# A change to a kernel

A Trainium2 kernel in raw Bass. Each change is traced through the code before it is run; then its result is given, and at the end why.

## The inputs

From the reference program:

~~~python
kernel_name = 'mk_adaln_ffn_d1_seqx_r4_7d5846'
~~~

The reference program's inputs, by name, type and shape:

~~~text
x: float32 [64, 64, 1024]
cond_128: float32 [64, 128]
L0_cond_W0: float32 [128, 128]
L0_cond_b0: float32 [128]
L0_cond_W1: float32 [128, 128]
L0_cond_b1: float32 [128]
L0_cond_W2: float32 [128, 8]
L0_cond_b2: float32 [8]
L0_cond_weight: float32 [8, 64, 64, 1]
L0_cond_bias_k: float32 [8, 64]
L0_ffn_weight: float32 [1024, 1024]
L0_ffn_bias: float32 [1024]
L0_ffn_lora_A: float32 [3, 16, 1024]
L0_ffn_lora_B: float32 [3, 1024, 16]
L0_ffn_lora_start_indices: int32 [4]
~~~

## The kernel

This version passes the check below. Parts that the changes do not touch are left out, as marked.

~~~python
from contextlib import ExitStack
import concourse.bass as bass
from concourse import mybir
BATCH = 64
CHAN = 64
HID = 1024
EMB = 128
NMIX = 8
NLORA = 3
RANK = 16
P = 128
SLOTS = P // CHAN
TILES = BATCH // SLOTS
PAIRS = TILES // 2
KC = HID // P
LR = NLORA * RANK
COLS = HID + LR
HK = KC // 2
HC = COLS // 2
PART = HC // 2
NPART = 2
XC = HK * P
A_AT = HC - LR
B11, B21, T2, T3, T1, B22, T4 = range(7)
NOPS = 7
# ... lines 26 to 28 left out
PLACE = {"A11": 0, "S1": 0, "A12": 1, "S4": 1, "S2": 2, "S3": 3, "A22": 4}
# ... lines 30 to 32 left out
FIRST_X = ((0, 0), (1, 0), (0, 1), (1, 1))
FIRST_PLACE = {(0, 0): 0, (0, 1): 1, (1, 1): 2, (1, 0): 3}
PLAIN = [(i, j, n) for n in range(2) for j in range(2) for i in range(2)]
B_BLOCKS = [(0, 0), (1, 0), (0, 1), (1, 1)]
PIECE_KC = 2
PIECES = [(b, c) for b in B_BLOCKS for c in range(0, HK, PIECE_KC)]
QUADS = ("11", "21", "12", "22")
HALF = 512
NH = HID // HALF
HALVES = [slice(h * HALF, (h + 1) * HALF) for h in range(NH)]
WARM = (20, 5, 5, 15)
SR = SLOTS * RANK
GROUPS = 3
LOW_T = SR
NCASE = NLORA + 1
MISC = GROUPS * SR
SUM_ROWS = GROUPS
BIAS = MISC + SLOTS * SUM_ROWS
UP_ROWS = BIAS + 2
TM_ROWS = BIAS - MISC
UP_DMAS = SLOTS * (GROUPS + 1) + 1
UP_W = LR * HID // P
BIAS_W = HID // P
FILL_W = RANK * HID // P
CONST_PARTS = {"batch_of_row": TILES, "slots": GROUPS * SLOTS, "parity": SLOTS, "batches": BATCH}
REP = P // NMIX
OSET = REP // SLOTS
OG = CHAN // OSET
COND_PARTS = {"cond": BATCH, "w0": P, "w1": P, "w2": NMIX, "b0": 1, "b1": 1}
WN = HID // P
WN_PLACES = 4
def adaln_ffn(nc, x, x_t, cond_pack, b2, mixw, bias_k, wa, up_b, b_rows, w_rows, a_rows, starts, consts, out):
# ... lines 65 to 70 left out
    up_dram = nc.dram_tensor("up_scratch", [GROUPS, NCASE * RANK, HID], F32, kind="Internal").ap()
    ws_dram = nc.dram_tensor("ws_scratch", [SUM_ROWS, NCASE, HID], F32, kind="Internal").ap()
    tm_dram = nc.dram_tensor("tm_scratch", [TM_ROWS, BATCH, CHAN], F32, kind="Internal").ap()
    bias_dram = nc.dram_tensor("bias_scratch", [2, HID], F32, kind="Internal").ap()
    ctx = ExitStack()
    with ctx:
        def sb(name, shape, dt=F32):
            return ctx.enter_context(nc.sbuf_tensor(name, shape, dt))
        def slab(name, size):
            sb(name, [P, size // 4])
            return nc.sbuf_base - size
        def at(name, shape, place, dt=F32):
            return nc.alloc_sbuf_tensor_at(name, shape, dt, offset=place)
        def ps(name, shape):
            return ctx.enter_context(nc.psum_tensor(name, shape, F32))
        def sem(name):
            return ctx.enter_context(nc.semaphore(name))
        wa_hi = sb("wa_hi", [P, NOPS, HK, HC], F32R)
        w_place = slab("w_slab", NOPS * HK * HC * 4)
        wa_lo = at("wa_lo", [P, NOPS, HK, HC], w_place, F32R)
# ... lines 91 to 101 stand in the diff
        cond_part, pos = {}, 0
        for name, width in COND_PARTS.items():
            cond_part[name] = cond_all[:, pos:pos + width]
            pos += width
        h1 = at("h1", [P, BATCH], u_place + 1344)
        h2 = at("h2", [P, BATCH], u_place + 1600)
        tm_sb = at("tm_sb", [BATCH, TM_ROWS, CHAN], u_place)
        att_rep = at("att_rep", [BATCH, REP, NMIX], u_place + 2048)
        att_diag = at("att_diag", [P, OSET, TILES], u_place + 2560)
        att_t = at("att_t", [NMIX, BATCH], u_place + 3584)
        bias_k_sb = at("bias_k_sb", [NMIX, CHAN], u_place + 3840)
        agg_b_hi = at("agg_b_hi", [BATCH, CHAN], u_place + 4096, F32R)
        agg_b_lo = at("agg_b_lo", [BATCH, CHAN], u_place + 4352)
# ... lines 115 to 131 stand in the diff
        p_sum = sb("p_sum", [P, RANK])
        b_cols = sb("b_cols", [P, WN, LR])
        b_red = sb("b_red", [P, WN, NLORA])
        ws_col = sb("ws_col", [P, NCASE, WN])
        ws_hi = sb("ws_hi", [NCASE * WN, P], F32R)
        ws_lo = sb("ws_lo", [NCASE * WN, P], F32R)
        a_sum = sb("a_sum", [LR, 1])
        a_rep = sb("a_rep", [LR, P])
# ... lines 140 to 162 left out
        case_i = sb("case_i", [P, BATCH], I32)
        group_a = ps("group_a", [P, NPART, HALF])
# ... lines 165 to 168 left out
        acc_a, acc_x = group_a[:, :, 0:PART], group_x[:, :, 0:PART]
        cond_ps = t_ps
        mix_ps = [spare_ps, *out_ps, spare_ps]
        abc_ps = out_ps[0][:, 0:LR]
        ws_ps = out_ps[1][0:NCASE * WN, 0:P]
# ... lines 174 to 179 stand in the diff
        cond_in = sem("cond_in")
        b2_in = sem("b2_in")
# ... lines 182 to 185 left out
        up_raw_in = sem("up_raw_in")
        b_cols_in = sem("b_cols_in")
        up_out = sem("up_out")
        ws_out = sem("ws_out")
        tm_out = sem("tm_out")
# ... lines 191 to 193 left out
        up_in = [sem(f"up_in{i}") for i in range(2)]
# ... lines 195 to 202 left out
        blk_cleared = sem("blk_cleared")
# ... lines 204 to 221 left out
        bounds_ready = sem("bounds_ready")
        masks_ready = sem("masks_ready")
# ... lines 224 to 230 stand in the diff
        abc_summed = sem("abc_summed")
        b_scaled = sem("b_scaled")
# ... lines 233 to 238 left out
        up_lo_ready = sem("up_lo_ready")
        x0_hi = sem("x0_hi")
        x0_lo = sem("x0_lo")
        w_hi_ready = sem("w_hi_ready")
        w_lo_ready = sem("w_lo_ready")
        w_sum_ready = sem("w_sum_ready")
        t_op_hi = [sem(f"t_op_hi{k}") for k in range(NOPS)]
        t_op_lo = [sem(f"t_op_lo{k}") for k in range(NOPS)]
        plain_done = sem("plain_done")
        xs_hi_ready = {name: sem(f"xs_hi_{name}") for name in PLACE}
        xs_lo_ready = {name: sem(f"xs_lo_{name}") for name in PLACE}
# ... lines 250 to 257 left out
        c21_made = sem("c21_made")
# ... lines 259 to 269 left out
        half_done = sem("half_done")
# ... lines 271 to 273 left out
        LAST = PAIRS - 1
        def is_pair(q, n):
            return isinstance(q, int) and q == n
# ... lines 277 to 281 left out
        def prod_by(q, name, part=NPART - 1):
# ... lines 283 to 289 left out
        def half_by(q, i, h):
            return q * 4 + (2 * i + h + 1)
# ... lines 292 to 295 left out
        def x_half(i, j):
            return raw[:, i, j * XC:(j + 1) * XC]
# ... lines 298 to 301 left out
        def _(sp):
# ... lines 303 to 305 left out
            def load_w(n):
                (j, half), c = PIECES[n]
                sp.dma_start(w_raw[:, RAW[j, half], c:c + PIECE_KC, :], wa[B_BLOCKS.index((j, half))][:, c:c + PIECE_KC, :]).then_inc(w_in[n], 16)
            def load_wn(n):
                place = n % WN_PLACES
                if n >= WN_PLACES:
                    sp.wait_ge(wn_summed, n - WN_PLACES + 1)
                if n == 0:
                    sp.dma_start(wn_sb[0:LR, 0, :], a_rows).then_inc(wn_in[0], 16)
                else:
                    sp.dma_start(wn_sb[:, place, :], w_rows[n - 1]).then_inc(wn_in[place], 16)
            def load_blk(j, i):
# ... lines 318 to 323 stand in the diff
                    for g in range(GROUPS):
                        lo = g * SR + slot * RANK
                        sp.dma_start(b_sel[lo:lo + RANK, i, :].bitcast(F32),
                                     up_dram[g, bass.ds(case * RANK, RANK), :]).then_inc(up_in[i], 16)
                    lo = MISC + slot * SUM_ROWS
                    sp.dma_start(b_sel[lo:lo + SUM_ROWS, i, :].bitcast(F32),
                                 ws_dram[:, bass.ds(case, 1), :].rearrange("g c o -> (g c) o")).then_inc(up_in[i], 16)
                sp.dma_start(t_parts[MISC:BIAS, i, :].bitcast(F32),
# ... lines 332 to 337 stand in the diff
            load_w(1)
            load_first(1)
            sp.dma_start(b2_sb[:], b2.to_broadcast([BATCH, NMIX])).then_inc(b2_in, 16)
            load_first(2)
            load_first(3)
            load_w(2)
            load_w(3)
# ... lines 345 to 362 stand in the diff
                rows = up_dram[g, :, :].rearrange("c o -> (c o)")
                sp.dma_start(rows[RANK * HID:].rearrange("(p f) -> p f", p=P), part[:, 0:UP_W].bitcast(F32)).then_inc(up_out, 16)
# ... lines 365 to 397 stand in the diff
            def reload_blk(q):
                sp.wait_ge(t_mixed, q * 2)
# ... lines 400 to 428 stand in the diff
                    sp.dma_start(out[TILES - 2 + i][:, HALVES[h]], xo[:, i, HALVES[h]]).then_inc(stored[i], 16)
            for i in range(2):
                sp.wait_ge(stored[i], 16 * (LAST + NH))
# ... lines 432 to 448 left out
        def _(act):
            def x_first_high(k):
                i, j = FIRST_X[k]
                act.wait_ge(x_first_in[k], 16)
                act.activation(xs[:, FIRST_PLACE[i, j], 0, :], x_half(i, j), ACT.Copy).then_inc(x0_hi, 1)
            def w_high(n):
                b, c = PIECES[n]
                act.wait_ge(w_in[n], 16)
# ... lines 457 to 468 stand in the diff
            def z_high(name, source):
                act.activation(quad(z_hi, name), source, ACT.Copy).then_inc(z_hi_ready[name], 1)
            def copy_p1(q):
                act.wait_ge(prods, prod_by(q, "P1"))
                if not is_pair(q, 1):
# ... lines 474 to 476 left out
            def z11_high(q):
                act.wait_ge(c11_made, q)
                act.wait_ge(half_done, half_by(q - 1, 0, 1))
                z_high("11", u[:, 1, :, :])
            def z12_high(q):
                act.wait_ge(c12_made, q)
# ... lines 483 to 489 stand in the diff
                z_high("21", u[:, 2, :, :])
            def blk_high(q, i):
                if not is_pair(q, 0):
                    act.wait_ge(half_done, half_by(q - 1, i, 1))
                act.wait_ge(blk_in[i], (q + 1) * 16 * SLOTS)
                act.activation(blk_hi[:, i, :], blk_f[:, i, :], ACT.Copy).then_inc(blk_hi_ready, 1)
            def t_high(q, i):
                act.wait_ge(t_mixed, tile_by(q, i))
                act.activation(t_parts[0:MISC, i, :], tile_ps[i][0:MISC, 0:P], ACT.Copy).then_inc(t_hi_ready, 1)
            def evict_mix(n):
# ... lines 500 to 506 stand in the diff
                if n == 0:
                    act.activation(wn_sb[0:LR, 0, :], wn_sb[0:LR, 0, :], ACT.Copy, accum_out=a_sum[:, 0:1]).then_inc(wn_summed, 1)
                else:
                    act.activation(wn_sb[:, place, :], wn_sb[:, place, :], ACT.Copy, accum_out=ws_col[:, 0, n - 1:n]).then_inc(wn_summed, 1)
            def tm_rows():
# ... lines 512 to 514 left out
                for n in range(SLOTS):
                    own, pos = const["parity"][0:BATCH, n:n + 1], n * SUM_ROWS
# ... lines 517 to 520 left out
            def plain_high(name, group, done):
                act.wait_ge(plain_done, done)
                z_high(name, group)
# ... lines 524 to 541 left out
            act.activation(att_t[:], cond_ps[0:NMIX, 192:192 + BATCH], ACT.Copy).then_inc(att_t_ready, 1)
            act.wait_ge(up_raw_in, 16)
            act.activation(up_hi[:], up_raw[:], ACT.Copy).then_inc(up_hi_ready, 1)
            w_high(4)
# ... lines 546 to 623 stand in the diff
            dve.memset(warm[:], 0.0).then_inc(warm_ready, 1)
            def x_first_low(k):
                i, j = FIRST_X[k]
                place = FIRST_PLACE[i, j]
                dve.wait_ge(x0_hi, k + 1)
                dve.tensor_tensor(xs[:, place, 1, :], x_half(i, j), xs[:, place, 0, :].bitcast(F32), ALU.subtract).then_inc(x0_lo, 1)
            def w_low(n):
                b, c = PIECES[n]
                part, k = (wa_hi, T3) if b == (0, 1) else (wa_lo, HI[b])
                dve.wait_ge(w_hi_ready, n + 1)
                dve.tensor_tensor(part[:, k, c:c + PIECE_KC, :], w_raw[:, RAW[b], c:c + PIECE_KC, :],
                                  wa_hi[:, HI[b], c:c + PIECE_KC, :].bitcast(F32), ALU.subtract).then_inc(w_lo_ready, 1)
            def w_sum(dst, a, b, before):
                if before:
                    dve.wait_ge(w_sum_ready, before)
# ... lines 639 to 648 stand in the diff
                    dve.tensor_tensor(x_half(1, 0), x_half(0, 0), x_half(1, 0), ALU.subtract).then_inc(s_made, 1)
                elif name == "S2":
                    dve.wait_ge(s_made, sum_by(q, "S3"))
                    dve.wait_ge(xs_lo_ready["A11"], q)
                    dve.tensor_tensor(x_half(0, 0), s1_raw[:], x_half(0, 0), ALU.subtract).then_inc(s_made, 1)
# ... lines 654 to 657 left out
            def left_low(q, name):
                place = PLACE[name]
                dve.wait_ge(xs_hi_ready[name], q)
                dve.tensor_tensor(xs[:, place, 1, :], left_raw(name), xs[:, place, 0, :].bitcast(F32),
                                  ALU.subtract).then_inc(xs_lo_ready[name], 1)
            def make_c11(q):
                dve.wait_ge(prods, prod_by(q, "P2"))
                dve.wait_ge(p1_copied, q)
                if not is_pair(q, 1):
                    dve.wait_ge(z_lo_ready["22"], q)
                dve.tensor_tensor(u[:, 1, :, :], acc_x, u[:, 0, :, :], ALU.add).then_inc(c11_made, 1)
            def make_u2(q):
                dve.wait_ge(prods, prod_by(q, "P6"))
                dve.wait_ge(c11_made, q)
                dve.tensor_tensor(u[:, 0, :, :], acc_a, u[:, 0, :, :], ALU.add).then_inc(u2_made, 1)
            def make_u3(q):
                dve.wait_ge(prods, prod_by(q, "P7"))
                dve.wait_ge(u2_made, q)
# ... lines 676 to 685 stand in the diff
                dve.wait_ge(prods, prod_by(q, "P3"))
                dve.wait_ge(u4_made, q)
                dve.tensor_tensor(u[:, 0, :, :], acc_x, u[:, 0, :, :], ALU.add).then_inc(c12_made, 1)
            def make_c21(q, part):
                dve.wait_ge(prods, prod_by(q, "P4", part))
                dve.tensor_tensor(u[:, 2, part, :], acc_a[:, part, :], u[:, 2, part, :], ALU.add).then_inc(c21_made, 1)
            def z_low(q, name, source):
                dve.wait_ge(z_hi_ready[name], q + 1)
                dve.tensor_tensor(quad(z_lo, name), source, quad(z_hi, name).bitcast(F32), ALU.subtract).then_inc(z_lo_ready[name], 1)
            def p_chain(q, i, order, source):
# ... lines 696 to 705 left out
            def blk_low(q, i):
                dve.wait_ge(blk_hi_ready, blk_by(q, i))
                dve.tensor_tensor(blk_lo[:, i, :], blk_f[:, i, :], blk_hi[:, i, :].bitcast(F32), ALU.subtract).then_inc(blk_lo_ready, 1)
            def t_low(q, i):
                dve.wait_ge(t_hi_ready, tile_by(q, i))
                low = slice(LOW_T, LOW_T + SR)
                dve.tensor_tensor(t_parts[low, i, :], tile_ps[i][low, 0:P], t_parts[low, i, :].bitcast(F32),
                                  ALU.subtract).then_inc(t_lo_ready, 1)
            def add_x(q, i, h):
# ... lines 715 to 725 stand in the diff
                dve.tensor_copy(starts_f[:], starts_i[:]).then_inc(starts_ready, 1)
                dve.wait_ge(starts_ready, 1)
# ... lines 728 to 734 left out
            def number_cases():
                batch = const["batches"]
                dve.tensor_scalar(case_f[:], batch, starts_f[:, 1:2], None, ALU.is_ge).then_inc(case_summed, 1)
                for n in range(2, NCASE):
                    dve.wait_ge(case_summed, n - 1)
                    dve.scalar_tensor_tensor(out=case_f[:], in0=batch, scalar=starts_f[:, n:n + 1], in1=case_f[:],
                                             op0=ALU.is_ge, op1=ALU.add).then_inc(case_summed, 1)
                dve.wait_ge(case_summed, NLORA)
                dve.tensor_copy(case_i[:], case_f[:]).then_inc(case_ready, 1)
# ... lines 744 to 775 left out
            for b in range(SLOTS):
                rows, groups = slice(b * CHAN, (b + 1) * CHAN), slice(b * OSET, (b + 1) * OSET)
                own = cond_ps[rows, 192:192 + BATCH].rearrange("p (t b) -> p b t", b=SLOTS)[:, b, :]
# ... lines 779 to 786 left out
            w_sum(T1, T3, T1, 0)
            dve.wait_ge(agg_b_hi_ready, 1)
# ... lines 789 to 823 stand in the diff
            def p_22(q):
                dve.wait_ge(c22_made, q)
                p_chain(q, 1, 0, u[:, 1, 1, PART - LR:PART])
# ... lines 827 to 904 stand in the diff
                for _ in range(n):
                    pe.matmul(spare_ps[:, 0:P], idle[:], idle[:], start=True, stop=True)
# ... lines 907 to 917 left out
            def plain(n):
                i, j, half = PLAIN[n]
                group = (group_a, group_x)[i]
                place = FIRST_PLACE[i, j]
# ... lines 922 to 926 left out
                lo = wa_hi[:, T3, :, :] if block_of == (0, 1) else wa_lo[:, HI[block_of], :, :]
                for c in range(HK):
                    if i == 0 and c % PIECE_KC == 0:
                        pe.wait_ge(w_lo_ready, PIECES.index((block_of, c)) + 1)
                    own = slice(c * P, (c + 1) * P)
                    for part in range(NPART):
                        cols = slice(part * PART, (part + 1) * PART)
                        for k, (x_part, w_part) in enumerate(((0, hi), (0, lo), (1, hi))):
                            mm = pe.matmul(group[:, part, 0:PART], xs[:, place, x_part, own], w_part[:, c, cols],
                                           start=(j == 0 and c == 0 and k == 0), stop=(j == 1 and c == HK - 1 and k == 2))
                mm.then_inc(plain_done, 1)
            def product(q, name, part):
                group = group_x if name in ("P2", "P7", "P3") else group_a
                left, op = LEFT[name], RIGHT[name]
                place = PLACE[left]
# ... lines 942 to 951 left out
                elif name == "P1":
                    pe.wait_ge(c21_made, q * NPART + (part + 1 - 2 * NPART) if part < NPART - 1 else (q - 1) * NPART)
                elif part == 0:
                    before = {"P2": (c12_made, q - 1), "P6": (p1_copied, q), "P7": (c11_made, q), "P5": (u2_made, q),
                              "P3": (u3_made, q), "P4": (c22_made, q)}[name]
                    pe.wait_ge(*before)
# ... lines 958 to 965 stand in the diff
                for name in names:
                    for part in range(NPART):
                        product(q, name, part)
            def mix_p(q, i):
                pe.wait_ge(p_ready[i], q + 1)
# ... lines 971 to 977 stand in the diff
            def mix_z(q, i, h):
# ... lines 979 to 1000 left out
            def mixing(n):
                if n == 0:
# ... lines 1003 to 1009 stand in the diff
                                   att_diag[:].rearrange("p o t -> p (o t)"), start=True, stop=True)
                mm.then_inc(mix_summed, 1)
# ... lines 1012 to 1022 left out
            plain(3)
            mixing(3)
# ... lines 1025 to 1063 stand in the diff
    from concourse.bass_utils import run_bass_kernel_spmd
    def layout(a, shape, axes):
# ... lines 1066 to 1102 left out
~~~

## The check

Each version is built for the chip and then run in the instruction-level simulator with its race detector on. The run must end, and the outputs must be finite and agree with the reference within bounds. A version can fail by a data race, a semaphore race, a deadlock, NaN or inf, wrong values, a read of memory that it has not written, or a refusal by the build. The simulator fills memory that was never written with NaN and refuses most reads of bytes that still belong to an earlier tile.

## Change 1, to the kernel above

~~~diff
--- before.py
+++ after.py
@@ -91,11 +91,17 @@
         w_raw = at("w_raw", [P, NOPS, HK, HC], w_place)
         RAW = {(0, 0): T1, (1, 0): T4, (0, 1): T3, (1, 1): T2}
         HI = {(0, 0): B11, (1, 0): B21, (0, 1): T4, (1, 1): B22}
+        def op_hi(k):
+            return wa_lo[:, T2, :, :] if k == T4 else wa_hi[:, k, :, :]
+        def op_lo(k):
+            return wa_hi[:, T4, :, :] if k == T2 else wa_lo[:, k, :, :]
         x_place = slab("x_slab", NPLACE * 2 * XC * 4)
         xs = at("xs", [P, NPLACE, 2, XC], x_place, F32R)
         mixw_sb = at("mixw_sb", [P, OG, SLOTS, CHAN], x_place + 4 * 2 * XC * 4)
         raw = sb("raw", [P, 2, HID])
-        s1_raw = sb("s1_raw", [P, XC])
+        s1_place = slab("s1_slab", XC * 4)
+        s1_raw = at("s1_raw", [P, XC], s1_place)
+        up_raw = at("up_raw", [P, UP_W + BIAS_W], s1_place)
         u_place = slab("u_slab", 3 * HC * 4)
         u = at("u", [P, 3, NPART, PART], u_place)
         cond_all = at("cond_all", [P, sum(COND_PARTS.values())], u_place)
@@ -115,17 +121,17 @@
         z_place = slab("z_slab", 2 * 2 * COLS * 4)
         z_hi = at("z_hi", [P, 2, COLS], z_place, F32R)
         z_lo = at("z_lo", [P, 2, COLS], z_place + 2 * COLS * 4, F32R)
-        up_raw = at("up_raw", [P, UP_W + BIAS_W], z_place)
-        up_hi = at("up_hi", [P, UP_W + BIAS_W], z_place + 1568, F32R)
-        up_lo = at("up_lo", [P, UP_W + BIAS_W], z_place + 3136, F32R)
         io_place = slab("io_slab", 2 * 2 * HID * 4)
         xo = at("xo", [P, 2, HID], io_place)
         b_sel = at("b_sel", [P, 2, HID], io_place + 2 * HID * 4, F32R)
         wn_sb = at("wn_sb", [P, WN_PLACES, HID], io_place)
         mix = sb("mix", [P, TILES, CHAN])
         blk_f = sb("blk_f", [P, 2, P])
-        blk_hi = sb("blk_hi", [P, 2, P], F32R)
-        blk_lo = sb("blk_lo", [P, 2, P], F32R)
+        blk_place = slab("blk_slab", 2 * 2 * P * 4)
+        blk_hi = at("blk_hi", [P, 2, P], blk_place, F32R)
+        blk_lo = at("blk_lo", [P, 2, P], blk_place + 2 * P * 4, F32R)
+        up_hi = at("up_hi", [P, UP_W + BIAS_W], blk_place, F32R)
+        up_lo = sb("up_lo", [P, UP_W + BIAS_W], F32R)
         t_parts = sb("t_parts", [P, 2, P], F32R)
         p_sel = sb("p_sel", [P, 2, MISC])
         p_own = sb("p_own", [P, NLORA, RANK])
@@ -174,6 +180,7 @@
         tile_ps = [t_ps, spare_ps]
         x_first_in = [sem(f"x_first_in{k}") for k in range(4)]
         raw_in = sem("raw_in")
+        raw12_in = sem("raw12_in")
         x_in = [sem(f"x_in{i}") for i in range(2)]
         w_in = [sem(f"w_in{n}") for n in range(len(PIECES))]
         wn_in = [sem(f"wn_in{n}") for n in range(WN_PLACES)]
@@ -224,7 +231,7 @@
         case_summed = sem("case_summed")
         case_ready = sem("case_ready")
         mix_summed = sem("mix_summed")
-        mix_ready = [sem(f"mix_ready{n}") for n in range(2)]
+        mix_ready = sem("mix_ready")
         wn_summed = sem("wn_summed")
         a_summed = sem("a_summed")
         a_rep_ready = sem("a_rep_ready")
@@ -318,6 +325,21 @@
                 for b in range(SLOTS):
                     own = slice(b * CHAN, (b + 1) * CHAN)
                     sp.dma_start(blk_f[own, i, own], mix[own, j, :]).then_inc(blk_in[i], 16)
+            def fill_b(j, i):
+                for slot in range(SLOTS):
+                    case = sp.value_load(case_i[0:1, bass.ds(j * SLOTS + slot, 1)], min_val=0, max_val=NCASE - 1)
+                    for g in range(GROUPS):
+                        lo = g * SR + slot * RANK
+                        sp.dma_start(b_sel[lo:lo + RANK, i, :].bitcast(F32),
+                                     up_dram[g, bass.ds(case * RANK, RANK), :]).then_inc(up_in[i], 16)
+                sp.dma_start(t_parts[MISC:BIAS, i, :].bitcast(F32),
+                             tm_dram.rearrange("n b c -> n (b c)")[:, bass.ts(j, P)]).then_inc(up_in[i], 16)
+            def fill_ws(j, i):
+                for slot in range(SLOTS):
+                    case = sp.value_load(case_i[0:1, bass.ds(j * SLOTS + slot, 1)], min_val=0, max_val=NCASE - 1)
+                    lo = MISC + slot * SUM_ROWS
+                    sp.dma_start(b_sel[lo:lo + SUM_ROWS, i, :].bitcast(F32),
+                                 ws_dram[:, bass.ds(case, 1), :].rearrange("g c o -> (g c) o")).then_inc(up_in[i], 16)
             def fill_up(j, i):
                 for slot in range(SLOTS):
                     case = sp.value_load(case_i[0:1, bass.ds(j * SLOTS + slot, 1)], min_val=0, max_val=NCASE - 1)
@@ -332,6 +354,11 @@
                              tm_dram.rearrange("n b c -> n (b c)")[:, bass.ts(j, P)]).then_inc(up_in[i], 16)
             def load_x(j, i):
                 sp.dma_start(xo[:, i, :], x[j]).then_inc(x_in[i], 16)
+            def load_raw(q):
+                sp.dma_start(x_half(0, 0), x_t[q][:, 0, 0:XC]).then_inc(raw_in, 16)
+                sp.dma_start(raw[:, 1, :], x_t[q][:, 1, :]).then_inc(raw_in, 16)
+            def load_raw12(q):
+                sp.dma_start(x_half(0, 1), x_t[q][:, 0, XC:]).then_inc(raw12_in, 16)
             sp.dma_start(cond_all[:], cond_pack).then_inc(cond_in, 16)
             load_first(0)
             load_w(0)
@@ -345,18 +372,21 @@
             sp.dma_start(bias_k_sb[:], bias_k).then_inc(bias_k_in, 16)
             sp.dma_start(const_all[:], consts).then_inc(const_in, 16)
             sp.dma_start(starts_i[:], starts.to_broadcast([P, NLORA + 1])).then_inc(starts_in, 16)
+            sp.dma_start(up_raw[:], up_b).then_inc(up_raw_in, 16)
+            load_w(4)
+            load_w(5)
             sp.wait_ge(mixw_cleared, 1)
             for b in range(SLOTS):
                 sp.dma_start(mixw_sb[b * CHAN:(b + 1) * CHAN, :, b, :], mixw).then_inc(mixw_in, 16)
-            sp.dma_start(up_raw[:], up_b).then_inc(up_raw_in, 16)
-            for n in range(4, len(PIECES)):
-                load_w(n)
+            load_w(6)
+            load_w(7)
             load_wn(0)
+            load_wn(1)
+            sp.wait_ge(x0_lo, len(FIRST_X))
+            load_raw(1)
+            load_raw12(1)
+            load_wn(2)
             sp.dma_start(b_cols[:], b_rows).then_inc(b_cols_in, 16)
-            sp.wait_ge(x0_lo, len(FIRST_X))
-            sp.dma_start(raw[:], x_t[1]).then_inc(raw_in, 16)
-            for n in range(1, WN_PLACES):
-                load_wn(n)
             sp.wait_ge(up_hi_ready, 1)
             sp.wait_ge(up_lo_ready, 1)
             for g, part in enumerate((up_hi, up_hi, up_lo)):
@@ -365,33 +395,35 @@
                 sp.dma_start(rows[0:RANK * HID].rearrange("(p f) -> p f", p=P), part[:, 0:FILL_W].bitcast(F32)).then_inc(up_out, 16)
             for n, part in enumerate((up_hi, up_lo)):
                 sp.dma_start(bias_dram[n, :].rearrange("(p f) -> p f", p=P), part[:, UP_W:].bitcast(F32)).then_inc(up_out, 16)
-            for n in range(WN_PLACES, WN + 1):
-                load_wn(n)
+            load_wn(3)
             sp.wait_ge(ones_made, 1)
             for i in range(2):
                 sp.dma_start(t_parts[BIAS:UP_ROWS, i, :].bitcast(F32), ones[:, i * P:(i + 1) * P]).then_inc(ones_in, 16)
+            sp.wait_ge(blk_cleared, 1)
+            sp.wait_ge(mix_ready, OG // 2)
+            for i in range(2):
+                load_blk(i, i)
             sp.wait_ge(tm_ready, 2 * SLOTS)
             sp.dma_start(tm_dram.rearrange("n b c -> b n c"), tm_sb[:]).then_inc(tm_out, 16)
-            sp.wait_ge(blk_cleared, 1)
-            for n in range(2):
-                sp.wait_ge(mix_ready[n], 2)
-            for i in range(2):
-                load_blk(i, i)
-            sp.wait_ge(wn_summed, WN + 1)
-            for i in range(2):
-                load_x(i, i)
+            for n in range(WN_PLACES, WN + 1):
+                load_wn(n)
+            sp.wait_ge(wn_summed, WN)
             sp.wait_ge(up_out, 16 * (2 * GROUPS + 2))
+            sp.wait_ge(tm_out, 16)
+            sp.wait_ge(case_ready, 1)
             for i in range(2):
                 sp.dma_start(b_sel[BIAS:UP_ROWS, i, :].bitcast(F32), bias_dram).then_inc(bias_in, 16)
+                fill_b(i, i)
             sp.wait_ge(ws_hi_ready, 1)
             sp.wait_ge(ws_lo_ready, 1)
             for g, part in enumerate((ws_hi, ws_hi, ws_lo)):
                 sp.dma_start(ws_dram[g, :, :].rearrange("c (b o) -> (c b) o", o=P), part[:].bitcast(F32)).then_inc(ws_out, 16)
-            sp.wait_ge(case_ready, 1)
-            sp.wait_ge(tm_out, 16)
+            sp.wait_ge(wn_summed, WN + 1)
+            for i in range(2):
+                load_x(i, i)
             sp.wait_ge(ws_out, 16 * SUM_ROWS)
             for i in range(2):
-                fill_up(i, i)
+                fill_ws(i, i)
             def store(q, i):
                 sp.wait_ge(half_added, half_by(q, i, 1))
                 sp.dma_start(out[q * 2 + i], xo[:, i, :]).then_inc(stored[i], 16)
@@ -400,29 +432,33 @@
                 sp.wait_ge(blk_lo_ready, q * 2)
                 for i in range(2):
                     load_blk(q * 2 + i, i)
-            def load_raw(q):
-                sp.wait_ge(xs_lo_ready["S4"], q - 1)
-                sp.wait_ge(xs_lo_ready["A22"], q - 1)
-                sp.dma_start(raw[:], x_t[q]).then_inc(raw_in, 16)
             def refill(q, i):
                 sp.wait_ge(half_done, half_by(q - 1, i, 1))
                 fill_up(q * 2 + i, i)
             def reload_x(q, i):
                 sp.wait_ge(stored[i], q * 16)
                 load_x(q * 2 + i, i)
+            def second_tile(q):
+                reload_x(q, 1)
+                refill(q, 1)
             def body(q):
+                if not is_pair(q, 1):
+                    store(q - 2, 1)
+                if not is_pair(q, LAST):
+                    sp.wait_ge(xs_lo_ready["A22"], q)
+                    load_raw(q + 1)
+                if not is_pair(q, 1):
+                    second_tile(q - 1)
+                if not is_pair(q, LAST):
+                    sp.wait_ge(xs_lo_ready["S4"], q)
+                    load_raw12(q + 1)
                 reload_blk(q)
-                if is_pair(q, 1):
-                    load_raw(q + 1)
                 refill(q, 0)
                 store(q - 1, 0)
-                if not is_pair(q, 1) and not is_pair(q, LAST):
-                    load_raw(q + 1)
                 reload_x(q, 0)
-                refill(q, 1)
-                store(q - 1, 1)
-                reload_x(q, 1)
             all_pairs(sp, body)
+            store(LAST - 1, 1)
+            second_tile(LAST)
             for i in range(2):
                 for h in range(NH):
                     sp.wait_ge(half_added, half_by(LAST, i, h))
@@ -457,12 +493,14 @@
                 act.activation(wa_hi[:, HI[b], c:c + PIECE_KC, :], w_raw[:, RAW[b], c:c + PIECE_KC, :], ACT.Copy).then_inc(w_hi_ready, 1)
             def t_op_high(k, made):
                 act.wait_ge(w_sum_ready, made)
-                act.activation(wa_hi[:, k, :, :], w_raw[:, k, :, :], ACT.Copy).then_inc(t_op_hi[k], 1)
+                act.activation(op_hi(k), w_raw[:, k, :, :], ACT.Copy).then_inc(t_op_hi[k], 1)
             def left_high(q, name, free):
                 if name in SUMS:
                     act.wait_ge(s_made, sum_by(q, name))
+                elif name == "A12":
+                    act.wait_ge(raw12_in, q * 16)
                 else:
-                    act.wait_ge(raw_in, q * 16)
+                    act.wait_ge(raw_in, q * 32)
                 if free is not None:
                     act.wait_ge(prods, prod_by(*free))
                 act.activation(xs[:, PLACE[name], 0, :], left_raw(name), ACT.Copy).then_inc(xs_hi_ready[name], 1)
@@ -483,7 +521,8 @@
                 z_high("12", u[:, 0, :, :])
             def z22_high(q):
                 act.wait_ge(c22_made, q)
-                act.wait_ge(half_done, half_by(q - 1, 1, 1))
+                if not is_pair(q, 0):
+                    act.wait_ge(half_done, half_by(q - 1, 1, 1))
                 z_high("22", u[:, 1, :, :])
             def z21_high(q):
                 act.wait_ge(c21_made, q * NPART)
@@ -500,7 +539,7 @@
                 act.wait_ge(mix_summed, n + 1)
                 lo = n * 2 * OSET
                 act.activation(mix[:, :, lo:lo + 2 * OSET].rearrange("p t o -> p o t"),
-                               mix_ps[n][:].rearrange("p (o t) -> p o t", t=TILES), ACT.Copy).then_inc(mix_ready[0], 1)
+                               mix_ps[n][:].rearrange("p (o t) -> p o t", t=TILES), ACT.Copy).then_inc(mix_ready, 1)
             def sum_wn(n):
                 place = n % WN_PLACES
                 act.wait_ge(wn_in[place], 16 * (n // WN_PLACES + 1))
@@ -546,78 +585,73 @@
             w_high(5)
             act.wait_ge(agg_b_summed, 1)
             act.activation(agg_b_hi[:], cond_ps[0:BATCH, 0:CHAN], ACT.Copy).then_inc(agg_b_hi_ready, 1)
-            act.wait_ge(up_out, 16 * (2 * GROUPS + 2))
             plain_high("11", acc_a, 3)
-            evict_mix(0)
-            plain_high("21", acc_x, 4)
+            for n in range(3):
+                evict_mix(n)
             w_high(6)
             w_high(7)
-            evict_mix(2)
+            plain_high("21", acc_x, 4)
+            evict_mix(3)
             tm_rows()
             sum_wn(0)
-            t_op_high(T1, 1)
+            sum_wn(1)
+            sum_wn(2)
             act.wait_ge(plain_done, 5)
             left_high(1, "A11", None)
-            sum_wn(1)
+            act.wait_ge(plain_done, 6)
             t_op_high(T2, 3)
-            act.wait_ge(plain_done, 6)
-            t_op_high(T3, 2)
-            sum_wn(2)
             plain_high("12", acc_a, 7)
             left_high(1, "A12", None)
             sum_wn(3)
             plain_high("22", acc_x, 8)
             left_high(1, "S2", None)
+            t_op_high(T3, 2)
             left_high(1, "S3", None)
-            sum_wn(4)
+            act.wait_ge(up_out, 16 * (2 * GROUPS + 2))
             for i in range(2):
                 blk_high(0, i)
-            t_op_high(T4, 4)
-            for n in range(5, WN + 1):
-                sum_wn(n)
             def body(q):
                 more = not is_pair(q, LAST)
                 if is_pair(q, 1):
                     act.wait_ge(tm_out, 16)
                     copy_p1(q)
+                    for i in (1, 0):
+                        t_high(0, i)
+                    t_op_high(T1, 1)
                     left_high(q, "S1", (q, "P1"))
-                    t_high(0, 1)
+                    sum_wn(4)
                     left_high(q, "S4", (q, "P2"))
-                    t_high(0, 0)
+                    for n in range(5, WN + 1):
+                        sum_wn(n)
+                    t_op_high(T4, 4)
                     left_high(q, "A22", None)
                     act.wait_ge(ws_turned, 1)
                     act.activation(ws_hi[:], ws_ps, ACT.Copy).then_inc(ws_hi_ready, 1)
-                    z11_high(q)
-                    blk_high(q, 0)
                 else:
+                    z21_high(q - 1)
                     left_high(q, "A22", (q - 1, "P4"))
-                    z21_high(q - 1)
+                    z22_high(q - 1)
+                    blk_high(q - 1, 1)
                     copy_p1(q)
+                    for i in (1, 0):
+                        t_high(q - 1, i)
                     left_high(q, "S1", (q, "P1"))
-                    blk_high(q, 0)
                     left_high(q, "S4", (q, "P2"))
-                    z11_high(q)
-                    blk_high(q, 1)
+                z11_high(q)
+                blk_high(q, 0)
                 if more:
                     left_high(q + 1, "S3", (q, "P7"))
                     left_high(q + 1, "A11", (q, "P5"))
-                if is_pair(q, 1):
-                    z22_high(q)
-                    if more:
-                        left_high(q + 1, "A12", (q, "P3"))
-                    blk_high(q, 1)
-                    t_high(q, 1)
-                else:
-                    z22_high(q)
-                    if more:
-                        left_high(q + 1, "A12", (q, "P3"))
-                    t_high(q, 1)
+                    left_high(q + 1, "A12", (q, "P3"))
                 z12_high(q)
-                t_high(q, 0)
                 if more:
                     left_high(q + 1, "S2", (q, "P6"))
             all_pairs(act, body)
             z21_high(LAST)
+            z22_high(LAST)
+            blk_high(LAST, 1)
+            for i in (1, 0):
+                t_high(LAST, i)
         @block.vector
         def _(dve):
             dve.memset(idle[:], 0.0).then_inc(idle_ready, 1)
@@ -639,10 +673,12 @@
                 dve.tensor_tensor(w_raw[:, dst, :, :], w_raw[:, a, :, :], w_raw[:, b, :, :], ALU.subtract).then_inc(w_sum_ready, 1)
             def t_op_low(k):
                 dve.wait_ge(t_op_hi[k], 1)
-                dve.tensor_tensor(wa_lo[:, k, :, :], w_raw[:, k, :, :], wa_hi[:, k, :, :].bitcast(F32), ALU.subtract).then_inc(t_op_lo[k], 1)
+                dve.tensor_tensor(op_lo(k), w_raw[:, k, :, :], op_hi(k).bitcast(F32), ALU.subtract).then_inc(t_op_lo[k], 1)
             def left_sum(q, name):
                 if name == "S1":
-                    dve.wait_ge(raw_in, q * 16)
+                    dve.wait_ge(raw_in, q * 32)
+                    if not is_pair(q, 1):
+                        dve.wait_ge(xs_lo_ready["S1"], q - 1)
                     dve.tensor_tensor(s1_raw[:], x_half(1, 0), x_half(1, 1), ALU.add).then_inc(s_made, 1)
                 elif name == "S3":
                     dve.wait_ge(s_made, sum_by(q, "S1"))
@@ -676,10 +712,11 @@
                 if not is_pair(q, 1):
                     dve.wait_ge(z_lo_ready["21"], q)
                 dve.tensor_tensor(u[:, 2, :, :], acc_x, u[:, 0, :, :], ALU.add).then_inc(u3_made, 1)
-            def make_u4_c22(q):
+            def make_u4(q):
                 dve.wait_ge(prods, prod_by(q, "P5"))
                 dve.wait_ge(u3_made, q)
                 dve.tensor_tensor(u[:, 0, :, :], acc_a, u[:, 0, :, :], ALU.add).then_inc(u4_made, 1)
+            def make_c22(q):
                 dve.wait_ge(z_lo_ready["11"], q + 1)
                 dve.tensor_tensor(u[:, 1, :, :], acc_a, u[:, 2, :, :], ALU.add).then_inc(c22_made, 1)
             def make_c12(q):
@@ -715,11 +752,6 @@
                 dve.wait_ge(x_in[i], (q + 1) * 16)
                 dve.wait_ge(half_done, half_by(q, i, h))
                 dve.tensor_tensor(xo[:, i, HALVES[h]], out_ps[h][:], xo[:, i, HALVES[h]], ALU.add).then_inc(half_added, 1)
-            def evict_mix(n):
-                dve.wait_ge(mix_summed, n + 1)
-                lo = n * 2 * OSET
-                dve.tensor_copy(mix[:, :, lo:lo + 2 * OSET].rearrange("p t o -> p o t"),
-                                mix_ps[n][:].rearrange("p (o t) -> p o t", t=TILES)).then_inc(mix_ready[1], 1)
             def make_masks():
                 dve.wait_ge(starts_in, 16)
                 dve.wait_ge(const_in, 16)
@@ -789,35 +821,31 @@
             dve.tensor_tensor(agg_b_lo[:], cond_ps[0:BATCH, 0:CHAN], agg_b_hi[:].bitcast(F32),
                               ALU.subtract).then_inc(agg_b_lo_ready, 1)
             z_low(0, "11", acc_a)
-            evict_mix(1)
-            z_low(0, "21", acc_x)
-            number_cases()
             w_low(6)
             w_low(7)
+            z_low(0, "21", acc_x)
             w_sum(T3, T2, T3, 1)
             w_sum(T2, T2, T1, 2)
-            evict_mix(3)
+            number_cases()
+            dve.wait_ge(wn_summed, 1)
+            dve.tensor_copy(a_rep[:], a_sum[:, 0:1].to_broadcast([LR, P])).then_inc(a_rep_ready, 1)
             left_low(1, "A11")
+            z_low(0, "12", acc_a)
+            dve.wait_ge(masks_ready, NLORA)
+            p_chain(0, 0, 0, group_a[:, 1, PART - LR:PART])
+            dve.wait_ge(up_lo_ready, 1)
             left_sum(1, "S1")
             left_sum(1, "S3")
             left_sum(1, "S2")
-            z_low(0, "12", acc_a)
-            dve.wait_ge(masks_ready, NLORA)
-            p_chain(0, 0, 0, group_a[:, 1, PART - LR:PART])
-            w_sum(T4, T4, T2, 3)
-            left_low(1, "A12")
             z_low(0, "22", acc_x)
             p_chain(0, 1, 1, group_x[:, 1, PART - LR:PART])
-            left_sum(1, "S4")
-            dve.wait_ge(w_sum_ready, 4)
+            left_low(1, "A12")
             t_op_low(T2)
             left_low(1, "S2")
+            t_op_low(T3)
+            left_low(1, "S3")
             for i in range(2):
                 blk_low(0, i)
-            left_low(1, "S3")
-            t_op_low(T3)
-            dve.wait_ge(wn_summed, 1)
-            dve.tensor_copy(a_rep[:], a_sum[:, 0:1].to_broadcast([LR, P])).then_inc(a_rep_ready, 1)
             def p_12(q):
                 dve.wait_ge(c12_made, q)
                 p_chain(q, 0, 1, u[:, 0, 1, PART - LR:PART])
@@ -827,78 +855,91 @@
             def body(q):
                 more = not is_pair(q, LAST)
                 if is_pair(q, 1):
+                    for i in (1, 0):
+                        t_low(0, i)
                     t_op_low(T1)
                     left_low(q, "S1")
-                    t_low(0, 1)
                     make_c11(q)
-                    t_low(0, 0)
+                    w_sum(T4, T4, T2, 3)
+                    left_sum(q, "S4")
                     left_low(q, "S4")
+                    make_u2(q)
                     sum_cases()
-                    make_u2(q)
+                    make_u3(q)
+                    make_u4(q)
+                    t_op_low(T4)
                     left_low(q, "A22")
-                    t_op_low(T4)
-                    make_u3(q)
                     dve.wait_ge(ws_hi_ready, 1)
                     dve.tensor_tensor(ws_lo[:], ws_ps, ws_hi[:].bitcast(F32), ALU.subtract).then_inc(ws_lo_ready, 1)
+                    make_c12(q)
                     left_sum(q + 1, "S1")
                     left_sum(q + 1, "S3")
                     left_low(q + 1, "S3")
-                    add_x(0, 0, 0)
-                    add_x(0, 0, 1)
+                    left_low(q + 1, "A11")
+                    for h in range(NH):
+                        add_x(0, 0, h)
                     z_low(q, "11", u[:, 1, :, :])
+                    make_c22(q)
+                    add_x(0, 1, 0)
+                    p_22(q)
+                    add_x(0, 1, 1)
                     blk_low(q, 0)
-                    make_u4_c22(q)
-                    p_22(q)
+                    p_12(q)
+                    left_sum(q + 1, "S2")
+                    left_low(q + 1, "A12")
+                    make_c21(q, 0)
+                    make_c21(q, 1)
+                    z_low(q, "12", u[:, 0, :, :])
+                    left_low(q + 1, "S2")
+                    left_sum(q + 1, "S4")
+                    return
+                z_low(q - 1, "21", u[:, 2, :, :])
+                left_low(q, "A22")
+                z_low(q - 1, "22", u[:, 1, :, :])
+                blk_low(q - 1, 1)
+                for i in (1, 0):
+                    t_low(q - 1, i)
+                left_low(q, "S1")
+                make_c11(q)
+                left_low(q, "S4")
+                add_x(q - 1, 0, 0)
+                if more:
+                    left_sum(q + 1, "S1")
+                    left_sum(q + 1, "S3")
+                make_u2(q)
+                add_x(q - 1, 0, 1)
+                z_low(q, "11", u[:, 1, :, :])
+                blk_low(q, 0)
+                make_u3(q)
+                if more:
+                    left_low(q + 1, "S3")
+                add_x(q - 1, 1, 0)
+                make_u4(q)
+                make_c22(q)
+                p_22(q)
+                if more:
                     left_low(q + 1, "A11")
                     left_sum(q + 1, "S2")
-                    add_x(0, 1, 0)
-                    make_c12(q)
-                    p_12(q)
-                    add_x(0, 1, 1)
-                    z_low(q, "22", u[:, 1, :, :])
-                    blk_low(q, 1)
-                else:
-                    add_x(q - 1, 0, 0)
-                    z_low(q - 1, "21", u[:, 2, :, :])
-                    left_low(q, "A22")
-                    left_low(q, "S1")
-                    add_x(q - 1, 0, 1)
-                    blk_low(q, 0)
-                    make_c11(q)
-                    left_low(q, "S4")
-                    add_x(q - 1, 1, 0)
-                    z_low(q, "11", u[:, 1, :, :])
-                    make_u2(q)
-                    add_x(q - 1, 1, 1)
-                    blk_low(q, 1)
-                    make_u3(q)
-                    if more:
-                        left_sum(q + 1, "S1")
-                        left_sum(q + 1, "S3")
-                        left_low(q + 1, "S3")
-                    make_u4_c22(q)
-                    p_22(q)
-                    if more:
-                        left_low(q + 1, "A11")
-                        left_sum(q + 1, "S2")
-                    make_c12(q)
-                    p_12(q)
-                    z_low(q, "22", u[:, 1, :, :])
-                t_low(q, 1)
-                t_low(q, 0)
+                make_c12(q)
+                p_12(q)
                 make_c21(q, 0)
+                if more:
+                    left_low(q + 1, "A12")
                 make_c21(q, 1)
                 z_low(q, "12", u[:, 0, :, :])
                 if more:
-                    left_low(q + 1, "A12")
                     left_low(q + 1, "S2")
                     left_sum(q + 1, "S4")
+                add_x(q - 1, 1, 1)
             all_pairs(dve, body)
-            add_x(LAST, 0, 0)
             z_low(LAST, "21", u[:, 2, :, :])
-            add_x(LAST, 0, 1)
-            for h in range(NH):
-                add_x(LAST, 1, h)
+            z_low(LAST, "22", u[:, 1, :, :])
+            blk_low(LAST, 1)
+            for i in (1, 0):
+                t_low(LAST, i)
+            for i in range(2):
+                for h in range(NH):
+                    add_x(LAST, i, h)
         @block.tensor
         def _(pe):
             def keep_warm(n):
@@ -958,8 +999,8 @@
                 cols = slice(part * PART, (part + 1) * PART)
                 for c in range(HK):
                     own = slice(c * P, (c + 1) * P)
-                    for k, (x_part, w_part) in enumerate(((0, wa_hi), (0, wa_lo), (1, wa_hi))):
-                        mm = pe.matmul(group[:, part, 0:PART], xs[:, place, x_part, own], w_part[:, op, c, cols],
+                    for k, (x_part, w_part) in enumerate(((0, op_hi(op)), (0, op_lo(op)), (1, op_hi(op)))):
+                        mm = pe.matmul(group[:, part, 0:PART], xs[:, place, x_part, own], w_part[:, c, cols],
                                        start=(c == 0 and k == 0), stop=(c == HK - 1 and k == 2))
                 mm.then_inc(prods, 1)
             def products(q, *names):
@@ -971,7 +1012,7 @@
                 pe.wait_ge(blk_in[i], (q + 1) * 16 * SLOTS)
                 if is_pair(q, 0):
                     pe.wait_ge(agg_b_lo_ready, 1)
-                    pe.wait_ge(mix_ready[1], 2)
+                    pe.wait_ge(mix_ready, OG // 2)
                 else:
                     pe.wait_ge(t_lo_ready, tile_by(q - 1, i))
                 pe.matmul(tile_ps[i][0:MISC, 0:P], p_sel[:, i, :], blk_f[:, i, :], start=True, stop=True).then_inc(t_mixed, 1)
@@ -1003,7 +1044,7 @@
                     pe.wait_ge(mixw_in, 16 * SLOTS)
                     pe.wait_ge(diag_ready, SLOTS)
                 if n == 3:
-                    pe.wait_ge(mix_ready[0], 1)
+                    pe.wait_ge(mix_ready, 1)
                 for k in range(2):
                     cols = slice(k * OSET * TILES, (k + 1) * OSET * TILES)
                     mm = pe.matmul(mix_ps[n][:, cols], mixw_sb[:, 2 * n + k, :, :].rearrange("p b i -> p (b i)"),
@@ -1025,39 +1066,35 @@
             for n in range(4, len(PLAIN)):
                 plain(n)
             def body(q):
+                products(q, "P1")
+                for i in (1, 0):
+                    mix_p(q - 1, i)
+                products(q, "P2")
                 if is_pair(q, 1):
-                    products(q, "P1")
-                    mix_p(0, 1)
-                    products(q, "P2")
-                    mix_p(0, 0)
                     pe.wait_ge(a_rep_ready, 1)
                     pe.matmul(abc_ps, a_rep[:], ident[0:LR, 0:LR], start=True, stop=True).then_inc(abc_summed, 1)
-                    products(q, "P6", "P7")
+                    products(q, "P6", "P7", "P5")
                     pe.wait_ge(ws_col_ready, 1)
                     pe.matmul(ws_ps, ws_col[:].rearrange("p c n -> p (c n)"), ident[:], start=True, stop=True).then_inc(ws_turned, 1)
-                    mix_z(0, 0, 0)
-                    mix_z(0, 0, 1)
-                    products(q, "P5")
-                    mix_z(0, 1, 0)
                     products(q, "P3")
-                    mix_z(0, 1, 1)
-                else:
-                    products(q, "P1")
-                    mix_z(q - 1, 0, 1)
-                    products(q, "P2")
-                    mix_z(q - 1, 1, 0)
-                    products(q, "P6")
-                    mix_z(q - 1, 1, 1)
-                    products(q, "P7", "P5", "P3")
-                mix_p(q, 1)
-                product(q, "P4", 0)
-                mix_p(q, 0)
-                product(q, "P4", 1)
-                mix_z(q, 0, 0)
+                    for i in range(2):
+                        for h in range(NH):
+                            mix_z(0, i, h)
+                    products(q, "P4")
+                    return
+                mix_z(q - 1, 0, 0)
+                products(q, "P6")
+                mix_z(q - 1, 0, 1)
+                products(q, "P7")
+                mix_z(q - 1, 1, 0)
+                products(q, "P5", "P3", "P4")
+                mix_z(q - 1, 1, 1)
             all_pairs(pe, body)
-            mix_z(LAST, 0, 1)
-            for h in range(NH):
-                mix_z(LAST, 1, h)
+            for i in (1, 0):
+                mix_p(LAST, i)
+            for i in range(2):
+                for h in range(NH):
+                    mix_z(LAST, i, h)
 def kernel(**inputs):
     import numpy as np
     import concourse.bacc as bacc
~~~

### Trace

1. The diff in order.
 - Allocation: `op_hi`/`op_lo` swap storage for T4 hi and T2 lo. `up_raw` moves onto the `s1_raw` slab, `up_hi` onto the `blk` slab, and `up_lo` gets its own buffer.
 - Semaphores: `raw12_in` is new, and `mix_ready` becomes one semaphore.
 - SP: `fill_b`, `fill_ws`, `load_raw` and `load_raw12` are split; the prologue order and `body` change.
 - ACT: T-operand storage, the `raw_in` count (32 per pair), all evictions of `mix`, `sum_wn` order, and `z21_high`/`z22_high`/`blk_high(.,1)`/`t_high` move into the next pair.
 - DVE: `make_u4` and `make_c22` are separated, with a new order throughout.
 - PE: `op_hi`/`op_lo` operands, `mix_p(q-1)` after P1, and `mix_z(q-1,1,1)` after P4.

2. Space. `up_raw` is 392 floats, 1568 bytes, inside the 2048-byte `s1_slab`. `up_hi` is 1568 bytes inside the 2048-byte `blk_slab`. The growth is `up_lo`, 1568 bytes. The remaining allocations are left out, so no total can be formed.

3. Are the aliased `up_*` bytes safe? `up_raw` is read by ACT for `up_hi` and by DVE for `up_lo`. DVE waits `up_lo_ready` 1 before `left_sum(1, "S1")` writes `s1_raw`. `up_hi` is read by DMAs counted in `up_out`; ACT waits `16 * (2 * GROUPS + 2)` = 128 before `blk_high(0, i)`, and `blk_low` waits for that. Both close.

4. Can T2's low part overwrite B12's high part too soon? `op_lo(T2)` is `wa_hi[T4]`, where `HI[(0,1)]` lives. Block (0,1) is used by plains 4 and 5. ACT waits `plain_done` 6 before `t_op_high(T2, 3)`, and `t_op_low(T2)` waits on that. `wa_hi[T3]` holds B12 lo, and `t_op_high(T3, 2)` follows the wait for 8. `op_hi(T4)` is `wa_lo[T2]`, the bytes of `w_raw[T2]`; their last reader is `w_sum(T4, T4, T2, 3)`, and ACT waits `w_sum_ready` 4. Closed.

5. Raw halves. Each pair adds 32 to `raw_in` and 16 to `raw12_in`. `load_raw(q+1)` waits `xs_lo_ready["A22"]` at q; on DVE the sums S1, S3, S2, S4 and the lows of A11, S3, S2 of pair q all come earlier. x_half(0,1) waits for the S4 low. `s1_raw` is guarded by the new `xs_lo_ready["S1"]` wait at q-1. The next pair's increments start only after this pair's are consumed, so no partial count can pass.

6. `wn_sb` over `xo`/`b_sel`. Chunks 0..8 use places 0,1,2,3,0,1,2,3,0. `b_sel` covers places 2 and 3; their last chunk is 7, and `wn_summed` 8 covers it. `xo` waits for 9. `fill_b` gives 7 DMAs and `fill_ws` 2, total 9 = `UP_DMAS`.

7. Does pair 1 deadlock? ACT waits `t_mixed` after P1; PE issues `mix_p(0,1)` and `mix_p(0,0)` there. `sum_wn(4)` needs `load_wn(4)`, which needs `wn_summed` 1. `ws_turned` comes after P5, which needs u2 and T1, both before `sum_cases` completes. `mix_z(0,0,*)` needs `ws_out`, and SP reaches that after `wn_summed` 9. ACT's `z11_high(1)` needs `half_done` 2, and DVE's `left_low(2, "S3")` follows it; then `add_x(0,0,h)` frees the output banks. The chain advances.

8. `mix_ready` reaches 4 from four ACT evictions, matching `OG // 2` = 4; mixing(3) waits for 1, which is evict 0, the user of `spare_ps`. Closed.

9. `t_parts`: `t_high(q-1, i)` waits for `mix_p(q-1, i)`, which PE issues after `mix_z(q-2,1,1)`. The Trainium skill says PE matmuls start and complete in program order, so the earlier reads are over.

10. Do the delayed z writes still wait for their readers? `z11_high(q)` waits `half_done` at half_by(q-1,0,1), and `z22_high(q)` at half_by(q-1,1,1). `z21_high(q)` has only `act.wait_ge(c21_made, q * NPART)`. Before the change `z22_high(q)` stood ahead of `z21_high(q)` on ACT, so its wait covered both. Now `body(q)` opens with `z21_high(q - 1)` and reaches `z22_high(q - 1)` later.

11. Which read is exposed? `z_hi` is [P, 2, 1072] and a quadrant is 536 wide. The output halves are 0:512 and 512:1024, so half 1 of tile 1 takes columns 512..535 from quadrant "21". The bodies of `quad` and `mix_z` are left out, but `z11_high` waiting for h = 1 rather than h = 0 agrees with this layout.

12. Trips. At q = 2, `z21_high(1)` follows `mix_z(0,1,1)`, which PE issues before P4 of pair 1; `c21_made` 2 implies P4, so it is ordered. At q = 3, ACT runs `z21_high(2)` on `c21_made` 4. That count comes from `make_c21(2, 1)`, which waits only for P4 of pair 2. PE's body(2) ends with `products(q, "P5", "P3", "P4")` and then `mix_z(1, 1, 1)`, so the count can be met while that `mix_z` is reading `z_hi`.

13. Could another wait order it? ACT's earlier entries are `blk_high(2,0)`, waiting half_by(1,0,1) = 6, then left parts waiting on P7, P5, P3, P6, and `z12_high(2)`. None reaches half_by(1,1,1) = 8. DVE's `add_x(1,1,1)` stands after both `make_c21` calls, so `c21_made` does not carry it. That order does protect `z_low(2, "21")`, but ACT's high write stays open. The same pattern recurs each pair, and for `z21_high(LAST)` against `mix_z(LAST-1,1,1)`.

14. Weighing. Aliases, counts and queues close. The unordered pair is ACT writing `z_hi` quadrant "21" against PE reading it in `mix_z(q-2,1,1)`, from the third pair on; it exists whatever the timing, so a race detector should report it first. The residual doubt is the unprinted `quad`/`mix_z` lines and the unformed space total. The forecast is a data race.

Verdict before the run: it fails with a data race (chance of passing: 14 in 100).

### Result

The version failed with a data race.

~~~text
RaceCondition: Single-core race (core 0)
WRITE(z_hi_66) without proper synchronization with prior op READ(z_hi_66) which is PE instruction #623, but this WRITE is only synchronized with PE instructions through #620.
Prior Instruction I-2431 :  PE Matmult out=[dt.float32@out_ps1_set:[[512, 128], [1, 512]]] in=[dt.float32r@z_hi_66_set+1584:[[2144, 128], [1, 512]], dt.float32r@blk_lo_72_set+128:[[256, 128], [1, 128]]] start_tensor_calc=False stop_tensor_calc=False tile_size=(128, 128) tile_position=(0, 0) 
Current Instruction I-1048 : ACT Activation wait:S[c21_made]>=R[Activation_tmp_1045] out=[dt.float32r@z_hi_66_set+1072:[[2144, 128], [1, 536]]] in=[dt.float32@u_55_set+1072:[[1608, 128], [1, 536]], 0, 1, 0] func=ActivationFunctionType.Copy  update:S[z_hi_21]++1
~~~

## Trying a fix

Steps 10 to 13 found this fault. The activation waiting on `c21_made` writes `z_hi` 1072 to 1607; the matmul reads 1584 to 2095, so 24 columns overlap. `z21_high` must itself supply the `half_by(q - 1, 1, 1)` wait; `z12_high` still follows `z11_high`'s wait.

~~~diff
--- before.py
+++ after.py
@@ -527,4 +527,5 @@
             def z21_high(q):
                 act.wait_ge(c21_made, q * NPART)
+                act.wait_ge(half_done, half_by(q - 1, 1, 1))
                 z_high("21", u[:, 2, :, :])
             def blk_high(q, i):
~~~

The write of quadrant "21" now waits for `mix_z(q - 1, 1, 1)`, also in the call with LAST. PE issues that `mix_z` before anything that needs this write, and `z22_high(q)` soon waits for the same count, so no new cycle appears. Calls start at pair 1, so the count is at least 4. No space changes. The remaining risk is a second race in the reordered later pairs or in left-out lines that the first one hid; a pass is likely. Chance of passing: 82 in 100.

The patched version passed the check.

The run confirms that the one added wait closes the reported race, and the check found no second fault behind it; the patched version was not run on a chip. The wait need not stand in `z21_high` itself: the same wait anywhere ahead of that write on ACT orders the write too, if it can be met there. It cures the fault. It gives up one overlap: `left_high(q, "A22", (q - 1, "P4"))`, queued behind `z21_high(q - 1)` on ACT, can no longer run beside `mix_z(q - 2, 1, 1)`. Placing that call ahead of `z21_high(q - 1)`, with the added wait kept, would leave the overlap possible; that order was not run.

## Why change 1 failed

Engines are ordered only through semaphores, and unsynchronised access to shared memory is a real hazard, as the Trainium skill's architecture overview states. Before the change, `z22_high(q)` ahead of `z21_high(q)` on ACT carried the wait, and PE issued `mix_z(q - 1, 1, 1)` before P4. The change removed the first for every such write, and the second from q = 2 on. A chip could feed the matmul overwritten z values; how often is not run.

The trace in hindsight. Steps 10 to 13 decided it and hold: the lost wait, the overlap in columns 512..535, and `half_done` 8 not being waited for before `z21_high(2)`. Step 1 is wrong in one item: `z21_high(q - 1)` already stood in the next pair's ACT body, after `left_high(q, "A22", ...)`. The change put it first there and moved `z22_high` behind it, as step 10 says.

Recounted: 392 floats give 1568 bytes, `half_by(1,1,1)` is 8, `half_by(1,0,1)` is 6, 7 + 2 DMAs match `UP_DMAS`, and `OG // 2` is 4.

Step 11 inferred the bodies of `quad` and `mix_z`, which are left out; the offsets in the message bear the inference out. Step 7's claim that `mix_z(0,0,*)` needs `ws_out`, and step 2's missing space total, also rested on left-out lines. The failing version reached the simulator, and the patched version passes with the same allocation, so the space doubt is settled.

To carry over. When instructions on in-order engines are reordered, list the semaphore waits that each write inherited from an earlier neighbour, and the reads that each awaited count implied through the reader's own queue. Then check that the write's own wait, or one still ahead of it, implies the last read of every overlapping column, especially where a reader's slice straddles two writers' blocks, as 512 does against 536.
